# A change to a kernel

A Trainium2 kernel in raw Bass. Each change is traced through the code before it is run; then its result is given, and at the end why.

## The inputs

From the reference program:

~~~python
kernel_name = 'mk_gnn_ffn_d1_gnn_r8_0b0455'
~~~

The reference program's inputs, by name, type and shape:

~~~text
x: float32 [1250, 768]
src: int32 [20000]
dst: int32 [20000]
L0_gnn_W_fc: float32 [64, 64]
L0_gnn_attn_l: float32 [12, 64]
L0_gnn_attn_r: float32 [12, 64]
L0_gnn_W_res: float32 [64, 64]
L0_ffn_gate_w: float32 [32, 768]
L0_ffn_W1: float32 [32, 768, 256]
L0_ffn_b1: float32 [32, 256]
L0_ffn_W2: float32 [32, 256, 256]
L0_ffn_b2: float32 [32, 256]
L0_ffn_W3: float32 [32, 256, 256]
L0_ffn_b3: float32 [32, 256]
L0_ffn_Wl: float32 [32, 256, 768]
L0_ffn_bl: float32 [32, 768]
~~~

## The kernel

This version passes the check below. Parts that the changes do not touch are left out, as marked.

~~~python
from contextlib import ExitStack
import concourse.bass as bass
from concourse import mybir
ALU = mybir.AluOpType
ACT = mybir.ActivationFunctionType
AX = mybir.AxisListType
F32 = mybir.dt.float32
BF16 = mybir.dt.bfloat16
F16 = mybir.dt.float16
I32 = mybir.dt.int32
U32 = mybir.dt.uint32
RMAX = bass.bass_isa.ReduceOp.max
P = 128
SLOPE = 0.2
LN_EPS = 1e-5
GSIZE = 2
WIN = 48
CRING = 8
WSTEP = CRING // GSIZE
WRING = 2
SRING = 4
ACAST = 6
BIAS1 = 6
NEG = 4
WSLOTS = 4
MAX_RANGE = 80.0
MAX_COUNT = 256.0
FAR = 8192.0
class Chain:
    def __init__(self, eng, sem):
        self.eng, self.sem, self.n = eng, sem, 0
    def link(self, ins):
        ins.then_inc(self.sem, 1)
        self.n = self.n + 1
        self.eng.wait_ge(self.sem, self.n)
def at_col(a, i):
    return a[:, i:i + 1] if isinstance(i, int) else a[:, bass.ds(i, 1)]
def at_mid(a, i):
    return a[:, i] if isinstance(i, int) else a[:, bass.ds(i, 1)].squeeze(1)
def run(eng, n, body, chain=None, links=0, first=False):
    n0 = chain.n if chain else 0
    if first:
        body(0, False)
    with eng.Fori(int(first), n - 1) as q:
        if chain:
            chain.n = n0 + q * links
        body(q, False)
    if chain:
        chain.n = n0 + (n - 1) * links
    body(n - 1, True)
def gnn_moe_kernel(nc, x, src, dst, W_fc, attn_l, attn_r, W_res, gate_w,
                   W1, b1, W2, b2, W3, b3, Wl, bl, out, h2_dram, y_dram, res_dram):
    N, F = x.shape
    H, D = attn_l.shape
    E = src.shape[0]
    NX, _, HID = W1.shape
    NT = -(-N // P)
    NP = NT * P
    LAST = N - (NT - 1) * P
    C6 = F // P
    HC = HID // P
    ET = E // P
    EREM = E - ET * P
    ETP = 160
    ET1 = ETP - P
    NG = ETP // GSIZE
    CW = NP + WIN
    KW = NT * WIN
    D1 = D + 1
    ITS = [(0, NT // 2), (NT // 2, NT)]
    PART = NT // 2 * P
    MORE = -(-N // WIN)
    OT = 2 * N // P
    assert NT == 10 and F == 768 and H == 12 and D == 64 and NX == 32 and HID == 256
    with ExitStack() as ctx:
        def sb(name, shape, dt=F32):
            return ctx.enter_context(nc.sbuf_tensor(name, shape, dt))
        def sem(name):
            return ctx.enter_context(nc.semaphore(name))
        banks = [ctx.enter_context(nc.psum_tensor(f"bank{i}", [P, 512], F32)) for i in range(6)]
        duo = ctx.enter_context(nc.psum_tensor("duo", [P, 2, 512], F32))
        ft = sb("ft", [P, NT * H * D1])
        xp_mem = sb("xp_mem", [P, 2 * 1950 + 1300])
# ... lines 84 to 94 left out
        cbf = cbf_mem[:, :].bitcast(BF16).rearrange("p (t n) -> p t n", t=NT)
# ... lines 96 to 102 left out
        mask, nmask = [], []
        off = 0
        for lo, hi in ITS:
# ... lines 106 to 110 left out
        def bias_bank(t, i):
            return banks[(1 + 2 * (t % 3) + i) % 6][:, 0:F // 2]
# ... lines 113 to 123 left out
        YR = 4
        ypair = [agg[:, 2 * F * i:2 * F * (i + 1)] for i in range(YR)]
        xres = [[ft[:, F * (4 + 2 * k + i):F * (5 + 2 * k + i)] for i in range(2)] for k in range(2)]
        def carve(mem, at_float, shape, dt=F32, parts=P):
            n = 1
            for d in shape:
                n *= d
            a = mem[0:parts, at_float:at_float + n]
            if dt != F32:
                a = a.bitcast(dt)
            if len(shape) > 1:
                names = "abcd"[:len(shape)]
                a = a.rearrange(f"p ({' '.join(names)}) -> p {' '.join(names)}",
                                **{c: d for c, d in zip(names[:-1], shape)})
            return a
# ... lines 139 to 184 left out
        before = sb("before", [P, P], BF16)
# ... lines 186 to 201 left out
        a12 = sb("a12", [P, NT, 2 * H])
# ... lines 203 to 221 left out
        a2b = sb("a2b", [P, NP])
# ... lines 223 to 239 left out
        slot_g = sb("slot_g", [P, NX], I32)
        gi = [sb(f"gi{i}", [P, 1], I32) for i in range(WSLOTS)]
        so = [sb(f"so{i}", [P, 1], I32) for i in range(2)]
        (const_ready, pool_chain, dve_chain, edges_zeroed, edges_in, gnnw_zeroed, gnnw_in, small_in,
         edges_float, edges_turned, lo_ready, lo_spread, key_ready, oha_ready, ohb_ready, window_done,
         window_added, counts_ready, bd_turned, bd_ready, bda_done, bda_ready, var1_ready, sd1_ready, var2_ready, sd2_ready, h_ready, h_turned, hT_ready,
         ft_done, ft_ready, res_copied, red_ready, allr_ready, fa_ready, e_made, e_ready, a2_turned, a2T_ready,
         small_turned, smallT_ready, a2m_ready, a2_spread, a2b_ready, compared, mask_ready, x_made, hi_ready,
         rest_made, mid_ready, xp_ready, sums_done, t2_ready, sums_added, x1_ready, h2_ready, h2_turned,
         h2T_ready, logits_done, logits_read, ex_in, ex_lg, ex_made, ex_ready, m_ready, rank_done, gm_ready, gm_turned,
         gmT_ready, sl_ready, slots_done, slots_ready, bias_done, base_ready, xg_zeroed, xg_turned, xgT_a,
         xgT_d, l1_done, g1_ready, l2_done, g2_ready, l3_done, z_ready, l4a_done, l4_done, ya_ready,
         yd_ready, gathers_begun, scatters_begun, neg_ready, ft_free, rden_ready, scaled, maxed, maxed_index, counts_added, counts_zeroed, const2_ready, far_ready, far_all_ready, flag1_ready, more_step, flag2_ready, wide_step, attention_done, rank_max_ready, rank_all_ready, flag3_ready, extra_step, ex_in_w, ex_in_x, ex_out,
         sum_ready, out_done) = [sem(n) for n in (
             "const_ready pool_chain dve_chain edges_zeroed edges_in gnnw_zeroed gnnw_in small_in "
             "edges_float edges_turned lo_ready lo_spread key_ready oha_ready ohb_ready window_done "
             "window_added counts_ready bd_turned bd_ready bda_done bda_ready var1_ready sd1_ready var2_ready sd2_ready h_ready h_turned hT_ready "
             "ft_done ft_ready res_copied red_ready allr_ready fa_ready e_made e_ready a2_turned a2T_ready "
             "small_turned smallT_ready a2m_ready a2_spread a2b_ready compared mask_ready x_made hi_ready "
             "rest_made mid_ready xp_ready sums_done t2_ready sums_added x1_ready h2_ready h2_turned "
             "h2T_ready logits_done logits_read ex_in ex_lg ex_made ex_ready m_ready rank_done gm_ready gm_turned "
             "gmT_ready sl_ready slots_done slots_ready bias_done base_ready xg_zeroed xg_turned xgT_a "
             "xgT_d l1_done g1_ready l2_done g2_ready l3_done z_ready l4a_done l4_done ya_ready "
             "yd_ready gathers_begun scatters_begun neg_ready ft_free rden_ready scaled maxed maxed_index counts_added counts_zeroed const2_ready far_ready far_all_ready flag1_ready more_step flag2_ready wide_step attention_done rank_max_ready rank_all_ready flag3_ready extra_step ex_in_w ex_in_x ex_out "
             "sum_ready out_done").split()]
        x_in = [sem(f"x_in{i}") for i in range(2)]
        res_out = [sem(f"res_out{i}") for i in range(2)]
        xr_in = [sem(f"xr_in{i}") for i in range(2)]
        h2_out = [sem(f"h2_out{i}") for i in range(2)]
        w_in = [sem(f"w_in{i}") for i in range(WSLOTS)]
        xg_in = [sem(f"xg_in{i}") for i in range(WSLOTS)]
        y_out = [sem(f"y_out{i}") for i in range(2)]
        ypair_in = [sem(f"ypair_in{i}") for i in range(YR)]
        MK = 8 + 5 * NG
        WH = 17
        W0, WT = 4, 6 + WH * H
        XS = 58
        X0, XK = XS + 4 * 2 * NT + 5, 20
        block = ctx.enter_context(nc.Block())
        def rows(t):
            return LAST if t == NT - 1 else P
        def chunks(a, c):
            n = a.shape[-1] // P
            return a.rearrange("p (q c) -> p c q", c=n)[:, c, :]
        @block.sync
        def _(sp):
# ... lines 286 to 316 left out
            def load_expert(e, s):
                for tile, w in ((w1s, W1), (w2s, W2), (w3s, W3), (wls, Wl)):
                    w_e = w[e] if isinstance(e, int) else w[bass.ds(e, 1), :, :].squeeze(0)
                    sp.dma_start(tile[s].rearrange("p c m -> p (c m)"),
                                 w_e.rearrange("(p c) m -> p (c m)", p=P)).then_inc(w_in[s], 16)
            sp.wait_ge(smallT_ready, 2)
            load_expert(0, 0)
            for i in range(2):
                sp.wait_ge(res_out[i], 16 * (NT // 2))
            sp.wait_ge(ft_free, 1)
            for t in range(NT + 1):
                if t == 2:
                    sp.wait_ge(attention_done, 1)
                if t >= 2:
                    sp.wait_ge(x1_ready, t - 1)
# ... lines 332 to 371 left out
        def _(pool):
# ... lines 373 to 408 left out
            def parts(h, s):
                pool.wait_ge(xp_ready, h + 1)
                for b in range(2):
                    g.tensor_tensor(x12[:, :, b, :], at_mid(ft4.rearrange("p t h e -> p h t e"), h),
                                    at_mid(e12[:, b].rearrange("p t h -> p h t"), h).unsqueeze(2)
                                    .broadcast_to([P, NT, D1]), ALU.mult).then_inc(x_made, 1)
                pool.wait_ge(hi_ready, h + 1)
                g.tensor_tensor(x12, x12, xp[s][:, :, 0], ALU.subtract).then_inc(rest_made, 1)
                pool.wait_ge(mid_ready, h + 1)
                g.tensor_tensor(xp[s][:, :, 2], x12, xp[s][:, :, 1], ALU.subtract).then_inc(xp_ready, 1)
# ... lines 419 to 428 left out
            pool.sem_inc(ft_free, 1)
            pool.wait_ge(rden_ready, 1)
            with pool.Fori(0, NT) as t:
                g.tensor_tensor(at_mid(base, t).rearrange("p (h e) -> p h e", h=H), at_mid(agg4, t)[:, :, 0:D],
                                at_mid(rden, t).unsqueeze(2).broadcast_to([P, H, D]), ALU.mult)\
                    .then_inc(scaled, 1)
            for i in range(2):
                pool.wait_ge(h2_out[i], 16 * (NT // 2))
# ... lines 437 to 443 left out
            def gather(e, b):
                ch.link(g.tensor_copy(gi[b][:, :], at_col(slot_g, e)))
                pool.sem_inc(gathers_begun, 1)
                g.indirect_dma_start(xg[b], None, h2_dram, bass.IndirectOffsetOnAxis(gi[b][:, 0:1], 0),
                                     bounds_check=token_bound, oob_is_err=False).then_inc(xg_in[b], 16)
            def scatter(e, b):
                ch.link(g.tensor_copy(so[b][:, :], at_col(slot_s, e)))
                pool.wait_ge(ya_ready, e + 1)
                pool.wait_ge(yd_ready, e + 1)
                pool.sem_inc(scatters_begun, 1)
                g.indirect_dma_start(y_dram, bass.IndirectOffsetOnAxis(so[b][:, 0:1], 0), ys[b], None,
                                     bounds_check=row_bound, oob_is_err=False).then_inc(y_out[b], 16)
            for s in range(WSLOTS):
                gather(s, s)
            def group(q, last):
                for s in range(WSLOTS):
                    e = q * WSLOTS + s
                    if not last:
                        pool.wait_ge(xg_turned, e + 1)
                        gather(e + WSLOTS, s)
                    pool.wait_ge(y_out[s % 2], q * 32 + 16 * (s // 2))
                    scatter(e, s % 2)
            pool.wait_ge(rank_max_ready, 1)
            g.partition_all_reduce(rank_all[:, :], rank_max[:, :], P, RMAX).then_inc(rank_all_ready, 1)
            run(pool, NX // WSLOTS, group, ch, 2 * WSLOTS, first=True)
            pool.wait_ge(flag3_ready, 1)
            with pool.If(pool.value_load(flags[0:1, 2:3]) > 0):
                g.iota(iota_o, pattern=[[1, OT]], base=0, channel_multiplier=0,
                       allow_small_or_imprecise_dtypes=True).then_inc(extra_step, 1)
                pool.wait_ge(y_out[0], NX // 2 * 16)
                with pool.Fori(0, OT) as j:
                    pool.wait_ge(extra_step, j * XK + (X0 + 1))
                    g.tensor_copy(gi[0][:, :], at_col(ov_g, j)).then_inc(extra_step, 1)
                    pool.wait_ge(extra_step, j * XK + (X0 + 2))
                    g.tensor_copy(so[0][:, :], at_col(ov_s, j)).then_inc(extra_step, 1)
                    pool.wait_ge(extra_step, j * XK + (X0 + 3))
                    pool.sem_inc(gathers_begun, 1)
                    g.indirect_dma_start(xg[0], None, h2_dram, bass.IndirectOffsetOnAxis(gi[0][:, 0:1], 0),
                                         bounds_check=token_bound, oob_is_err=False).then_inc(ex_in_x, 16)
                    pool.wait_ge(extra_step, j * XK + (X0 + XK - 1))
                    pool.sem_inc(scatters_begun, 1)
                    g.indirect_dma_start(y_dram, bass.IndirectOffsetOnAxis(so[0][:, 0:1], 0), ys[0], None,
                                         bounds_check=row_bound, oob_is_err=False).then_inc(ex_out, 16)
                    pool.wait_ge(ex_out, j * 16 + 16)
                    pool.sem_inc(extra_step, 2)
        @block.vector
        def _(dve):
            v = nc.vector
            ch = Chain(dve, dve_chain)
            link = ch.link
            dve.sem_inc(window_added, WRING)
            dve.sem_inc(compared, 2 * NT)
            dve.sem_inc(sums_added, SRING)
            dve.wait_ge(edges_in, 16 * 6)
            v.tensor_copy(edges_f[:, 0:2, :], edges[:, 0:2, :]).then_inc(edges_float, 1)
            v.tensor_copy(edges_f[0:ET1, 2:4, :], edges[0:ET1, 2:4, :]).then_inc(edges_float, 1)
            dve.wait_ge(edges_float, 2)
            v.tensor_reduce(tmin[:, 0:1], edges_f[:, 1, :], AX.X, ALU.min).then_inc(edges_float, 1)
            v.tensor_reduce(tmin[0:ET1, 1:2], edges_f[0:ET1, 3, :], AX.X, ALU.min).then_inc(edges_float, 1)
            dve.wait_ge(edges_turned, 1)
            link(v.tensor_copy(lo_row[0:1, :], banks[1][0:1, 0:ETP]))
            link(v.tensor_reduce(lo_min[0:1, :], lo_row[0:1, :].rearrange("p (g k) -> p g k", k=GSIZE),
                                 AX.X, ALU.min))
            v.tensor_copy(lo_int[0:1, :], lo_min[0:1, :]).then_inc(lo_ready, 1)
# ... lines 508 to 518 left out
            link(v.scalar_tensor_tensor(key[:, :], jt_f[:, :], float(WIN), dd[:, :], ALU.mult, ALU.add))
            v.tensor_reduce(far[:, :], pen[:, :], AX.X, ALU.max).then_inc(far_ready, 1)
            v.tensor_tensor(key[:, :], key[:, :], pen[:, :], ALU.add).then_inc(key_ready, 1)
            dve.wait_ge(bd_turned, 1)
# ... lines 523 to 528 left out
            dve.wait_ge(const_ready, 1)
            def one_hot_rows(q, part):
                n = CRING // 2
                r0 = part * n
                dve.wait_ge(window_done, q * WSTEP + (part + 1) * (WSTEP // 2))
                v.tensor_tensor(oha[:, r0:r0 + n, :], iota_p[:, :].unsqueeze(1).broadcast_to([P, n, P]),
                                (jp_h[:, q * CRING + r0:q * CRING + r0 + n] if isinstance(q, int) else
                                 jp_h[:, bass.ds(q * CRING + r0, n)]).unsqueeze(2).broadcast_to([P, n, P]),
                                ALU.is_equal).then_inc(oha_ready, n)
            def one_hot_columns(q, part, i):
                r = part * CRING // 2 + i
                v.tensor_scalar(ohb[:, r, :], iota_k[:, :], at_col(key, q * CRING + r), None,
                                ALU.is_equal).then_inc(ohb_ready, 1)
            def add_window(q, part, i):
                w = part * WSTEP // 2 + i
                gq = q * WSTEP + w
                lo = dve.value_load(at_col(lo_int[0:1, :], gq), min_val=0, max_val=N - 1)
                dve.wait_ge(window_done, gq + (WSTEP + 1))
                dve.wait_ge(window_added, gq + WRING)
                v.tensor_tensor(c32[:, :, bass.ds(lo, WIN)], c32[:, :, bass.ds(lo, WIN)],
                                banks[w % WRING][:, 0:KW].rearrange("p (t n) -> p t n", t=NT), ALU.add)\
                    .then_inc(window_added, 1)
# ... lines 551 to 564 left out
            def norm(t, xin, hout, var_ready, sd_ready, done, meanwhile=None):
                for i in range(2):
                    link(v.bn_stats(bns[:, i, :], xin[:, i * F // 2:(i + 1) * F // 2]))
                dve.wait_ge(done, t)
                link(v.bn_aggr(mv[:, :], bns[:, :, :]))
                v.tensor_scalar(ve[:, :], mv[:, 1:2], LN_EPS, None, ALU.add).then_inc(var_ready, 1)
                if meanwhile:
                    meanwhile()
                dve.wait_ge(sd_ready, t + 1)
                link(v.reciprocal(rstd[:, :], sd[:, :]))
                v.tensor_scalar(hout, xin, mv[:, 0:1], rstd[:, 0:1], ALU.subtract, ALU.mult).then_inc(done, 1)
            def norm1(t, s, q):
                dve.wait_ge(x_in[s], q * 16 + 16)
                dve.wait_ge(h_turned, t + 1)
                norm(t, xt[s], ht[s], var1_ready, sd1_ready, h_ready)
            def copy_sums(t):
                s = t % 2
                if t >= 2:
                    dve.wait_ge(res_out[s], t // 2 * 16)
                dve.wait_ge(ft_done, t * 2 + 2)
                v.tensor_copy(rt[s][:, 0:512], banks[4][:, :]).then_inc(res_copied, 1)
                v.tensor_copy(rt[s][:, 512:F], banks[5][:, 0:F - 512]).then_inc(res_copied, 1)
                v.tensor_copy(a12[:, t], banks[5][:, 256:256 + 2 * H]).then_inc(res_copied, 1)
# ... lines 588 to 592 left out
            QT = ETP // CRING // NT
# ... lines 594 to 607 left out
            dve.wait_ge(window_added, NG + WRING)
            dve.wait_ge(far_all_ready, 1)
            v.tensor_copy(flags[0:1, 0:1], far_all[0:1, :]).then_inc(flag1_ready, 1)
            dve.wait_ge(flag1_ready, 1)
            with dve.If(dve.value_load(flags[0:1, 0:1]) > 0):
                with dve.Fori(0, MORE) as p_:
                    n = p_ * MK
                    for i, make in enumerate((
# ... lines 616 to 623 left out
                            lambda: v.tensor_tensor(key[:, :], key[:, :], pen, ALU.add))):
                        dve.wait_ge(more_step, n + (i + 1))
                        make().then_inc(more_step, 1)
                    with dve.Fori(0, NG) as gq:
                        m = n + gq * 5
                        dve.wait_ge(more_step, m + 9)
                        v.tensor_tensor(oha[:, 0:GSIZE, :], iota_p[:, :].unsqueeze(1).broadcast_to([P, GSIZE, P]),
                                        jp_h[:, bass.ds(gq * GSIZE, GSIZE)].unsqueeze(2)
                                        .broadcast_to([P, GSIZE, P]), ALU.is_equal).then_inc(more_step, 1)
                        for r in range(GSIZE):
                            v.tensor_scalar(ohb[:, r, :], iota_k[:, :], at_col(key, gq * GSIZE + r), None,
                                            ALU.is_equal).then_inc(more_step, 1)
                        lo = dve.value_load(at_col(lo_int[0:1, :], gq), min_val=0, max_val=N)
                        dve.wait_ge(more_step, m + 13)
                        v.tensor_tensor(c32[:, :, bass.ds(lo, WIN)], c32[:, :, bass.ds(lo, WIN)],
                                        banks[0][:, 0:KW].rearrange("p (t n) -> p t n", t=NT), ALU.add)\
                            .then_inc(more_step, 1)
                dve.wait_ge(more_step, 1 + MORE * MK)
            dve.sem_inc(counts_added, 1)
            dve.wait_ge(res_copied, 3 * NT)
            v.tensor_reduce(red[:, 0:1], a12[:, :, 0:H], AX.XY, ALU.max).then_inc(red_ready, 1)
            link(v.tensor_scalar(na1[:, :, :], a12[:, :, 0:H], -1.0, None, ALU.mult))
            v.tensor_reduce(red[:, 1:2], na1[:, :, :], AX.XY, ALU.max).then_inc(red_ready, 1)
            v.tensor_reduce(degree[:, ACAST:NT], c32[:, ACAST:NT, 0:NP], AX.X, ALU.add)\
                .then_inc(counts_ready, NT - ACAST)
# ... lines 649 to 652 left out
            link(v.tensor_scalar(fa[:, 0], sA[:, :, :], 1.0 - SLOPE, 0.0, ALU.mult, ALU.min))
            v.tensor_scalar(fa[:, 1], sA[:, :, :], SLOPE - 1.0, 0.0, ALU.mult, ALU.min).then_inc(fa_ready, 1)
            v.tensor_copy(cbf[:, ACAST:NT, :], c32[:, ACAST:NT, 0:NP]).then_inc(counts_ready, 1)
            dve.wait_ge(small_turned, 1)
            v.tensor_copy(gateT[:, :, :], banks[3][:, 0:C6 * NX].rearrange("p (c n) -> p c n", c=C6))\
# ... lines 658 to 660 left out
            dve.wait_ge(counts_ready, NT + 1)
            v.tensor_reduce(red[:, 2:3], degree[:, :], AX.X, ALU.max).then_inc(red_ready, 1)
            dve.wait_ge(allr_ready, 2)
            link(v.tensor_tensor(flag_f[:, 0:1], allr[0:1, 0:1], allr[0:1, 1:2], ALU.add))
            link(v.tensor_scalar(flag_f[:, 1:2], flag_f[:, 0:1], MAX_RANGE, None, ALU.is_gt))
            link(v.tensor_scalar(flag_f[:, 2:3], allr[0:1, 2:3], MAX_COUNT, None, ALU.is_gt))
            link(v.tensor_tensor(flag_f[:, 3:4], flag_f[:, 1:2], flag_f[:, 2:3], ALU.max))
            v.tensor_copy(flags[0:1, 1:2], flag_f[:, 3:4]).then_inc(flag2_ready, 1)
            dve.wait_ge(flag2_ready, 1)
            dve.wait_ge(e_ready, 1)
            for i in range(2):
                dve.wait_ge(res_out[i], 16 * (NT // 2))
            def masks(h, i, add):
                lo, hi = ITS[i]
                dve.wait_ge(a2b_ready, h * 4 + (2 if i == 0 else 4))
                dve.wait_ge(sums_done, h * NT + (ITS[0][1] if i == 0 else NT))
                for jt in range(NT):
                    v.scalar_tensor_tensor(mask[i][:, jt, :], a2b[:, lo * P:hi * P], at_col(na1[:, jt, :], h),
                                           cbf[:, jt, lo * P:hi * P], ALU.is_ge, ALU.mult).then_inc(compared, 1)
                    if jt in (4, 7, 9):
                        add((4, 7, 9).index(jt))
                dve.wait_ge(compared, h * (2 * NT) + (2 * NT + (i + 1) * NT))
                v.tensor_tensor(nmask[i][:, NEG:NT], mask[i][:, NEG:NT], cbf[:, NEG:NT, lo * P:hi * P],
                                ALU.subtract).then_inc(mask_ready, 1)
                add(3)
                add(4)
            def add_sum(h, s, t):
                r = (s * NT + t) % SRING
                dve.wait_ge(t2_ready, h * NT + (t + 1))
                v.scalar_tensor_tensor(at_mid(agg4[:, t], h), banks[r][:, 0:D1], at_col(f12[:, 0, t, :], h),
                                       t2[:, r, :], ALU.mult, ALU.subtract).then_inc(sums_added, 1)
            def heads(hh, last):
                for s in range(2):
                    h = hh * 2 + s
                    masks(h, 1, lambda t: add_sum(h, s, t))
                    if last and s == 1:
                        for t in range(NT // 2, NT):
                            add_sum(h, s, t)
                    else:
                        masks(h + 1, 0, lambda t: add_sum(h, s, NT // 2 + t))
            wide = dve.value_load(flags[0:1, 1:2])
            with dve.If(wide < 1):
                for i, (lo, hi) in enumerate(ITS):
                    v.tensor_scalar(nmask[i][:, 0:NEG], cbf[:, 0:NEG, lo * P:hi * P], -1.0, None, ALU.mult)\
                        .then_inc(neg_ready, 1)
                masks(0, 0, lambda jt: None)
                run(dve, H // 2, heads)
                dve.wait_ge(sums_added, SRING + H * NT)
            with dve.Else():
                with dve.Fori(0, NT) as t:
# ... lines 711 to 719 left out
                    with dve.Fori(0, H) as h:
# ... lines 721 to 732 left out
                        dve.wait_ge(wide_step, c + 7)
                        v.tensor_reduce(m_row[:, :], p_row, AX.X, ALU.max).then_inc(wide_step, 1)
                        dve.wait_ge(wide_step, c + 8)
                        v.tensor_scalar(e_row, e_row, m_row[:, 0:1], 0.0, ALU.subtract, ALU.min)\
# ... lines 737 to 750 left out
            link(v.tensor_scalar(rden[:, :, :], agg4[:, :, :, D], 1e-37, None, ALU.max))
            v.reciprocal(rden[:, :, :], rden[:, :, :]).then_inc(rden_ready, 1)
            def x1_norm(t, s, q):
                bt = at_mid(base, t)
                dve.wait_ge(xr_in[s], q * 32 + 32)
                dve.wait_ge(scaled, t + 1)
                link(v.tensor_tensor(bt, bt, xres[1][s], ALU.add))
                v.scalar_tensor_tensor(bt, bt, 0.0, xres[0][s], ALU.max, ALU.add).then_inc(x1_ready, 1)
                dve.wait_ge(x1_ready, t + 1)
                dve.wait_ge(h2_turned, t + 1)
                dve.wait_ge(h2_out[s], q * 16)
                norm(t, bt, xg[s], var2_ready, sd2_ready, h2_ready,
                     (lambda: largest(t - 2)) if t >= 2 else None)
            def largest(t):
                dve.wait_ge(logits_read, t + 1)
                v.max(mx8[:, t, :], lg[:, t, :]).then_inc(maxed, 1)
                dve.wait_ge(maxed, t + 1)
                v.max_index(ix8[:, t, :], mx8[:, t, :], lg[:, t, :]).then_inc(maxed_index, 1)
# ... lines 769 to 823 left out
            def add_biases(ts):
                for t in ts:
                    dve.wait_ge(bias_done, t + 1)
                    for i in range(2):
                        v.tensor_tensor(base[:, t, i * F // 2:(i + 1) * F // 2],
                                        base[:, t, i * F // 2:(i + 1) * F // 2], bias_bank(t, i), ALU.add)\
                            .then_inc(base_ready, 1)
            add_biases(range(BIAS1))
            def turn(e, b):
                dve.wait_ge(xg_turned, e + 1)
                v.tensor_copy(xgT[b][:, 3:6, :], duo[:, 1, 0:3 * P].rearrange("p (c n) -> p c n", c=3))\
                    .then_inc(xgT_d, 1)
# ... lines 836 to 850 left out
            with dve.If(dve.value_load(flags[0:1, 2:3]) > 0):
                step = [1]
                def then(ins):
                    ins.then_inc(extra_step, 1)
                    step[0] += 1
                    dve.wait_ge(extra_step, step[0])
# ... lines 857 to 904 left out
                with dve.Fori(0, OT) as j:
# ... lines 906 to 917 left out
                    for i in range(2):
                        v.tensor_scalar(ys[0][:, i * F // 2:(i + 1) * F // 2], banks[4 + i][:, 0:F // 2],
                                        at_col(ov_v[:, 1, :], j), None, ALU.mult).then_inc(extra_step, 1)
                dve.wait_ge(extra_step, X0 + OT * XK + 1)
            add_biases(range(BIAS1, NT))
            dve.wait_ge(base_ready, 2 * NT)
            for t in range(NT):
                dve.wait_ge(ypair_in[t % YR], 16 * (t // YR + 1))
                for k in range(2):
                    ins = v.tensor_tensor(base[0:rows(t), t, :], base[0:rows(t), t, :],
                                          ypair[t % YR][0:rows(t), F * k:F * (k + 1)], ALU.add)
                    if k == 0:
                        link(ins)
                    else:
                        ins.then_inc(sum_ready, 1)
        @block.scalar
        def _(act):
            a = nc.scalar
            def deviation(t, var_ready, sd_ready):
                act.wait_ge(var_ready, t + 1)
                a.activation(sd[:, :], ve[:, :], ACT.Sqrt).then_inc(sd_ready, 1)
            deviation(0, var1_ready, sd1_ready)
            def tiles1(q, last):
                for s in range(2):
                    t = q * 2 + s
                    act.wait_ge(h_turned, t + 3)
                    for i in range(2):
                        a.activation(hTt[s][:, 3 * i:3 * i + 3, :],
                                     duo[:, i, 0:3 * P].rearrange("p (c n) -> p c n", c=3), ACT.Copy)\
                            .then_inc(hT_ready, 1)
                    if not (last and s == 1):
# ... lines 949 to 955 left out
            run(act, NT // 2, tiles1)
            act.wait_ge(counts_added, 1)
            for jt in range(ACAST):
                a.activation(cbf[:, jt, :], c32[:, jt, 0:NP], ACT.Copy, accum_out=degree[:, jt:jt + 1])\
                    .then_inc(counts_ready, 1)
            act.wait_ge(fa_ready, 1)
            for b in range(2):
                a.activation(e12[:, b], a12[:, :, 0:H], ACT.Exp, bias=nA[:, b:b + 1],
                             scale=1.0 if b == 0 else SLOPE).then_inc(e_made, 1)
            a.activation(f12[:, :, :, :].rearrange("p b t h -> p (b t h)"),
                         fa[:, :, :, :].rearrange("p b t h -> p (b t h)"), ACT.Exp).then_inc(e_made, 1)
            act.wait_ge(a2_turned, 1)
            for i in range(3):
                n = min(512, NP - 512 * i)
                a.activation(a2T[:, 512 * i:512 * i + n], banks[i][0:H, 0:n], ACT.Copy).then_inc(a2T_ready, 1)
            act.wait_ge(e_made, 3)
            act.sem_inc(e_ready, 1)
            act.wait_ge(a2T_ready, 3)
            def pick(h):
                act.wait_ge(a2_spread, h)
                a.activation(a2m[:, :], a2T[:, :], ACT.Copy, scale=at_col(ident[0:H, :], h)).then_inc(a2m_ready, 1)
            def spread0(h):
                act.wait_ge(a2_spread, h + 1)
                act.wait_ge(compared, h * (2 * NT) + NT)
                a.activation(a2b[:, 0:512], banks[4][:, :], ACT.Copy).then_inc(a2b_ready, 1)
                a.activation(a2b[:, 512:PART], duo[:, 0, 0:PART - 512], ACT.Copy).then_inc(a2b_ready, 1)
            def spread1(h):
                act.wait_ge(compared, h * (2 * NT) + 2 * NT)
                a.activation(a2b[:, PART:1024], duo[:, 0, PART - 512:512], ACT.Copy).then_inc(a2b_ready, 1)
                a.activation(a2b[:, 1024:NP], duo[:, 1, 0:NP - 1024], ACT.Copy).then_inc(a2b_ready, 1)
            def high(h, s):
                act.wait_ge(x_made, h * 2 + 2)
                act.wait_ge(sums_done, h * NT)
                a.activation(xp[s][:, :, 0], x12, ACT.Copy).then_inc(hi_ready, 1)
            def middle(h, s):
                act.wait_ge(rest_made, h + 1)
                a.activation(xp[s][:, :, 1], x12, ACT.Copy).then_inc(mid_ready, 1)
            def second_sums(h, s, ts):
                for t in ts:
                    r = (s * NT + t) % SRING
                    act.wait_ge(sums_done, h * NT + (t + 1 + NT))
                    a.activation(t2[:, r, :], banks[r][:, D1:2 * D1], ACT.Copy,
                                 scale=at_col(f12[:, 1, t, :], h)).then_inc(t2_ready, 1)
            def heads(hh, last):
                for s in range(2):
                    h = hh * 2 + s
                    more = not (last and s == 1)
                    if more:
                        spread0(h + 1)
                        high(h + 1, 1 - s)
                    second_sums(h, s, range(0, NT // 2))
                    if more:
                        middle(h + 1, 1 - s)
                        spread1(h + 1)
                        if not (last and s == 0):
                            pick(h + 2)
                    second_sums(h, s, range(NT // 2, NT))
            pick(0)
            high(0, 0)
            spread0(0)
            middle(0, 0)
            spread1(0)
            act.wait_ge(flag2_ready, 1)
            with act.If(act.value_load(flags[0:1, 1:2]) < 1):
                pick(1)
                run(act, H // 2, heads)
            with act.Else():
                act.wait_ge(wide_step, 2)
                for i in range(3):
                    n = min(512, NP - 512 * i)
                    a.activation(a2T[:, 512 * i:512 * i + n], banks[i][0:H, 0:n], ACT.Copy).then_inc(wide_step, 1)
                with act.Fori(0, NT) as t:
                    with act.Fori(0, H) as h:
                        c = t * WT + h * WH + (W0 + 7)
                        act.wait_ge(wide_step, c)
                        a.activation(a2m[:, :], a2T[:, :], ACT.Copy, scale=at_col(ident[0:H, :], h))\
                            .then_inc(wide_step, 1)
# ... lines 1033 to 1035 left out
            def tiles2(q, last):
                for s in range(2):
                    t = q * 2 + s
                    if not (last and s == 1):
                        deviation(t + 1, var2_ready, sd2_ready)
                    act.wait_ge(h2_turned, t + 3)
                    for i in range(2):
                        a.activation(xgT[s][:, 3 * i:3 * i + 3, :],
                                     duo[:, i, 0:3 * P].rearrange("p (c n) -> p c n", c=3), ACT.Copy)\
                            .then_inc(h2T_ready, 1)
                    act.wait_ge(logits_done, t + 1)
                    a.activation(at_mid(lg, t), banks[4 + s][:, 0:NX], ACT.Copy).then_inc(logits_read, 1)
# ... lines 1048 to 1058 left out
            def turn(e, b):
                act.wait_ge(xg_turned, e + 1)
                a.activation(xgT[b][:, 0:3, :], duo[:, 0, 0:3 * P].rearrange("p (c n) -> p c n", c=3), ACT.Copy)\
                    .then_inc(xgT_a, 1)
            def gelu1(e, b):
                for m in range(HC):
                    act.wait_ge(l1_done, e * 2 + (m + 1))
                    a.activation(hid[0][b][:, m, :], banks[m][:, 0:P], ACT.Gelu,
                                 bias=at_col(bT[:, 0, m, :], e)).then_inc(g1_ready, 1)
            def group(q, last):
                for s in range(WSLOTS):
# ... lines 1070 to 1073 left out
                    for m in range(HC):
                        act.wait_ge(l2_done, e * 2 + (m + 1))
                        a.activation(hid[1][b][:, m, :], banks[2 + m][:, 0:P], ACT.Gelu,
                                     bias=at_col(bT[:, 1, m, :], e)).then_inc(g2_ready, 1)
                    if more:
                        gelu1(e + 1, 1 - b)
                    act.wait_ge(l4a_done, e + 1)
                    act.wait_ge(y_out[b], q * 32 + 16 * (s // 2))
                    a.activation(ys[b][:, 0:F // 2], banks[4][:, 0:F // 2], ACT.Copy,
                                 scale=at_col(slot_v[:, 1, :], e)).then_inc(ya_ready, 1)
            turn(0, 0)
            gelu1(0, 0)
            run(act, NX // WSLOTS, group, first=True)
            act.wait_ge(flag3_ready, 1)
            with act.If(act.value_load(flags[0:1, 2:3]) > 0):
                with act.Fori(0, OT) as j:
# ... lines 1090 to 1098 left out
        def _(pe):
            T = nc.tensor
# ... lines 1101 to 1121 left out
            def windows(q, part):
                for w in range(part * WSTEP // 2, (part + 1) * WSTEP // 2):
                    pe.wait_ge(window_added, q * WSTEP + (w + 1))
                    for k in range(GSIZE):
                        r = w * GSIZE + k
                        pe.wait_ge(oha_ready, q * CRING + (r + 1))
                        pe.wait_ge(ohb_ready, q * CRING + (r + 1))
                        ins = T.matmul(banks[w % WRING][:, 0:KW], oha[:, r, :], ohb[:, r, :],
                                       start=(k == 0), stop=(k == GSIZE - 1))
                    ins.then_inc(window_done, 1)
            pe.wait_ge(bda_ready, 1)
            def transposes(tile, done):
                for c in range(C6):
                    ins = T.transpose(duo[:, c // 3, P * (c % 3):P * (c % 3) + P],
                                      tile(c), ident[:, :])
                ins.then_inc(done, 1)
# ... lines 1138 to 1187 left out
            def spread(h):
                pe.wait_ge(a2m_ready, h + 1)
                pe.wait_ge(a2b_ready, h * 4)
                T.matmul(banks[4][:, :], ones_f[0:H, :], a2m[:, 0:512], start=True, stop=True)
                T.matmul(duo[:, 0, :], ones_f[0:H, :], a2m[:, 512:1024], start=True, stop=True)
                T.matmul(duo[:, 1, 0:NP - 1024], ones_f[0:H, :], a2m[:, 1024:NP], start=True, stop=True)\
                    .then_inc(a2_spread, 1)
            def heads(hh, last):
                for s in range(2):
                    h = hh * 2 + s
                    if not (last and s == 1):
                        spread(h + 1)
                    pe.wait_ge(xp_ready, h + 2)
                    for i, (lo, hi) in enumerate(ITS):
                        pe.wait_ge(mask_ready, h * 2 + (i + 1))
                        for t in range(lo, hi):
                            r = (s * NT + t) % SRING
                            pe.wait_ge(sums_added, h * NT + (t + 1))
                            cols = slice((t - lo) * P, (t - lo + 1) * P)
                            for jt in range(NT):
                                both = 2 if jt < NEG else 1
                                for k in range(3):
                                    T.matmul(banks[r][:, 0:both * D1], mask[i][:, jt, cols],
                                             xp[s][:, jt, k, 0:both].rearrange("p b e -> p (b e)"),
                                             start=(jt == 0 and k == 0), stop=False)
                            for jt in range(NT):
                                for k in range(3):
                                    ins = T.matmul(banks[r][:, D1:2 * D1], nmask[i][:, jt, cols],
                                                   xp[s][:, jt, k, 1, :], start=False,
                                                   stop=(jt == NT - 1 and k == 2))
                            ins.then_inc(sums_done, 1)
# ... lines 1219 to 1255 left out
            def tiles2(q, last):
                for s in range(2):
                    t = q * 2 + s
                    pe.wait_ge(h2_ready, t + 1)
                    pe.wait_ge(h2T_ready, t * 2)
                    transposes(lambda c: chunks(xg[s], c), h2_turned)
                    pe.wait_ge(h2T_ready, t * 2 + 2)
                    pe.wait_ge(logits_read, q * 2)
                    for c in range(C6):
                        ins = T.matmul(banks[4 + s][:, 0:NX], xgT[s][:, c, :], gateT[:, c, :],
                                       start=(c == 0), stop=(c == C6 - 1))
                    ins.then_inc(logits_done, 1)
# ... lines 1268 to 1287 left out
            def biases(ts):
                for t in ts:
                    if t >= 3:
                        pe.wait_ge(base_ready, 2 * (t - 2))
                    for i in range(2):
                        ins = T.matmul(bias_bank(t, i), gmT[:, t * P:(t + 1) * P],
                                       bln[:, i * F // 2:(i + 1) * F // 2], start=True, stop=True)
                    ins.then_inc(bias_done, 1)
            biases(range(BIAS1))
            pe.wait_ge(base_ready, 2 * BIAS1)
            def turn(e, q, s):
                pe.wait_ge(xg_in[s], q * 16 + 16)
                pe.wait_ge(xgT_a, e)
                pe.wait_ge(xgT_d, e)
                transposes(lambda c: chunks(xg[s], c), xg_turned)
            def layer1(e, s, b, m, q):
                if m == 0:
                    pe.wait_ge(w_in[s], q * 64 + 64)
                    pe.wait_ge(xgT_a, e + 1)
                    pe.wait_ge(xgT_d, e + 1)
                pe.wait_ge(g1_ready, e * 2 + (m - 1) if not isinstance(e, int) or e > 0 else 0)
                for c in range(C6):
                    ins = T.matmul(banks[m][:, 0:P], chunks(w1s[s][:, c, :], m), xgT[b][:, c, :],
                                   start=(c == 0), stop=(c == C6 - 1))
                ins.then_inc(l1_done, 1)
            def layer(w, xin, done):
                for m in range(HC):
                    for c in range(HC):
                        ins = T.matmul(banks[2 + m][:, 0:P], chunks(w[:, c, :], m), xin[:, c, :],
                                       start=(c == 0), stop=(c == HC - 1))
                    ins.then_inc(done, 1)
# ... lines 1319 to 1384 left out
_INS = ['x', 'src', 'dst', 'L0_gnn_W_fc', 'L0_gnn_attn_l', 'L0_gnn_attn_r', 'L0_gnn_W_res', 'L0_ffn_gate_w',
        'L0_ffn_W1', 'L0_ffn_b1', 'L0_ffn_W2', 'L0_ffn_b2', 'L0_ffn_W3', 'L0_ffn_b3', 'L0_ffn_Wl', 'L0_ffn_bl']
_DEBUG = False
def kernel(**inputs):
# ... lines 1389 to 1394 left out
    for name in _INS:
        a = _np.ascontiguousarray(inputs[name])
        arrays[f"in_{name}"] = a
        args.append(nc.dram_tensor(f"in_{name}", a.shape, _mybir.dt.from_np(a.dtype), kind="ExternalInput").ap())
    n, f = inputs['x'].shape
    padded = -(-n // 128) * 128
    out = nc.dram_tensor("out", (n, f), _mybir.dt.float32, kind="ExternalOutput").ap()
    kind = "ExternalOutput" if _DEBUG else "Internal"
    h2 = nc.dram_tensor("h2", (padded, f), _mybir.dt.float32, kind=kind).ap()
    y = nc.dram_tensor("y", (2 * padded, f), _mybir.dt.float32, kind=kind).ap()
    res = nc.dram_tensor("res", (padded, f), _mybir.dt.float32, kind=kind).ap()
# ... lines 1406 to 1409 left out
~~~

## The check

Each version is built for the chip and then run in the instruction-level simulator with its race detector on. The run must end, and the outputs must be finite and agree with the reference within bounds. A version can fail by a data race, a semaphore race, a deadlock, NaN or inf, wrong values, a read of memory that it has not written, or a refusal by the build. The simulator fills memory that was never written with NaN and refuses most reads of bytes that still belong to an earlier tile.

## Change 1, to the kernel above

~~~diff
--- before.py
+++ after.py
@@ -21,7 +21,9 @@
 SRING = 4
 ACAST = 6
 BIAS1 = 6
-NEG = 4
+SIGN0 = 4
+SIGNM = 7
+NEG = 2
 WSLOTS = 4
 MAX_RANGE = 80.0
 MAX_COUNT = 256.0
@@ -68,6 +70,7 @@
     KW = NT * WIN
     D1 = D + 1
     ITS = [(0, NT // 2), (NT // 2, NT)]
+    NS = NT - SIGN0
     PART = NT // 2 * P
     MORE = -(-N // WIN)
     OT = 2 * N // P
@@ -249,7 +252,7 @@
          h2T_ready, logits_done, logits_read, ex_in, ex_lg, ex_made, ex_ready, m_ready, rank_done, gm_ready, gm_turned,
          gmT_ready, sl_ready, slots_done, slots_ready, bias_done, base_ready, xg_zeroed, xg_turned, xgT_a,
          xgT_d, l1_done, g1_ready, l2_done, g2_ready, l3_done, z_ready, l4a_done, l4_done, ya_ready,
-         yd_ready, gathers_begun, scatters_begun, neg_ready, ft_free, rden_ready, scaled, maxed, maxed_index, counts_added, counts_zeroed, const2_ready, far_ready, far_all_ready, flag1_ready, more_step, flag2_ready, wide_step, attention_done, rank_max_ready, rank_all_ready, flag3_ready, extra_step, ex_in_w, ex_in_x, ex_out,
+         yd_ready, gathers_begun, scatters_begun, neg_ready, signs_begun, signed, multiplied, cut, ft_free, rden_ready, scaled, maxed, maxed_index, counts_added, counts_zeroed, const2_ready, far_ready, far_all_ready, flag1_ready, more_step, flag2_ready, wide_step, attention_done, rank_max_ready, rank_all_ready, flag3_ready, extra_step, ex_in_w, ex_in_x, ex_out,
          sum_ready, out_done) = [sem(n) for n in (
              "const_ready pool_chain dve_chain edges_zeroed edges_in gnnw_zeroed gnnw_in small_in "
              "edges_float edges_turned lo_ready lo_spread key_ready oha_ready ohb_ready window_done "
@@ -260,7 +263,7 @@
              "h2T_ready logits_done logits_read ex_in ex_lg ex_made ex_ready m_ready rank_done gm_ready gm_turned "
              "gmT_ready sl_ready slots_done slots_ready bias_done base_ready xg_zeroed xg_turned xgT_a "
              "xgT_d l1_done g1_ready l2_done g2_ready l3_done z_ready l4a_done l4_done ya_ready "
-             "yd_ready gathers_begun scatters_begun neg_ready ft_free rden_ready scaled maxed maxed_index counts_added counts_zeroed const2_ready far_ready far_all_ready flag1_ready more_step flag2_ready wide_step attention_done rank_max_ready rank_all_ready flag3_ready extra_step ex_in_w ex_in_x ex_out "
+             "yd_ready gathers_begun scatters_begun neg_ready signs_begun signed multiplied cut ft_free rden_ready scaled maxed maxed_index counts_added counts_zeroed const2_ready far_ready far_all_ready flag1_ready more_step flag2_ready wide_step attention_done rank_max_ready rank_all_ready flag3_ready extra_step ex_in_w ex_in_x ex_out "
              "sum_ready out_done").split()]
         x_in = [sem(f"x_in{i}") for i in range(2)]
         res_out = [sem(f"res_out{i}") for i in range(2)]
@@ -492,7 +495,7 @@
             ch = Chain(dve, dve_chain)
             link = ch.link
             dve.sem_inc(window_added, WRING)
-            dve.sem_inc(compared, 2 * NT)
+            dve.sem_inc(compared, 2 * SIGN0)
             dve.sem_inc(sums_added, SRING)
             dve.wait_ge(edges_in, 16 * 6)
             v.tensor_copy(edges_f[:, 0:2, :], edges[:, 0:2, :]).then_inc(edges_float, 1)
@@ -674,12 +677,21 @@
                 lo, hi = ITS[i]
                 dve.wait_ge(a2b_ready, h * 4 + (2 if i == 0 else 4))
                 dve.wait_ge(sums_done, h * NT + (ITS[0][1] if i == 0 else NT))
-                for jt in range(NT):
+                for jt in range(SIGN0):
                     v.scalar_tensor_tensor(mask[i][:, jt, :], a2b[:, lo * P:hi * P], at_col(na1[:, jt, :], h),
                                            cbf[:, jt, lo * P:hi * P], ALU.is_ge, ALU.mult).then_inc(compared, 1)
-                    if jt in (4, 7, 9):
-                        add((4, 7, 9).index(jt))
-                dve.wait_ge(compared, h * (2 * NT) + (2 * NT + (i + 1) * NT))
+                    if jt == 2:
+                        add(0)
+                n = (h * 2 + i) * 2
+                for b, (j0, j1) in enumerate(((SIGN0, SIGNM), (SIGNM, NT))):
+                    dve.wait_ge(signed, h * (2 * NS) + (2 * NS + i * NS + j1 - SIGN0))
+                    v.tensor_tensor(mask[i][:, j0:j1], mask[i][:, j0:j1], cbf[:, j0:j1, lo * P:hi * P],
+                                    ALU.mult).then_inc(multiplied, 1)
+                    add(1 + b)
+                    dve.wait_ge(multiplied, n + (b + 1))
+                    v.tensor_scalar(mask[i][:, j0:j1], mask[i][:, j0:j1], 0.0, None, ALU.max).then_inc(cut, 1)
+                dve.wait_ge(compared, h * (2 * SIGN0) + (2 * SIGN0 + (i + 1) * SIGN0))
+                dve.wait_ge(cut, n + 2)
                 v.tensor_tensor(nmask[i][:, NEG:NT], mask[i][:, NEG:NT], cbf[:, NEG:NT, lo * P:hi * P],
                                 ALU.subtract).then_inc(mask_ready, 1)
                 add(3)
@@ -933,6 +945,7 @@
         @block.scalar
         def _(act):
             a = nc.scalar
+            act.sem_inc(signed, 2 * NS)
             def deviation(t, var_ready, sd_ready):
                 act.wait_ge(var_ready, t + 1)
                 a.activation(sd[:, :], ve[:, :], ACT.Sqrt).then_inc(sd_ready, 1)
@@ -976,11 +989,13 @@
                 a.activation(a2m[:, :], a2T[:, :], ACT.Copy, scale=at_col(ident[0:H, :], h)).then_inc(a2m_ready, 1)
             def spread0(h):
                 act.wait_ge(a2_spread, h + 1)
-                act.wait_ge(compared, h * (2 * NT) + NT)
+                act.wait_ge(compared, h * (2 * SIGN0) + SIGN0)
+                act.wait_ge(signed, h * (2 * NS) + NS)
                 a.activation(a2b[:, 0:512], banks[4][:, :], ACT.Copy).then_inc(a2b_ready, 1)
                 a.activation(a2b[:, 512:PART], duo[:, 0, 0:PART - 512], ACT.Copy).then_inc(a2b_ready, 1)
             def spread1(h):
-                act.wait_ge(compared, h * (2 * NT) + 2 * NT)
+                act.wait_ge(compared, h * (2 * SIGN0) + 2 * SIGN0)
+                act.wait_ge(signed, h * (2 * NS) + 2 * NS)
                 a.activation(a2b[:, PART:1024], duo[:, 0, PART - 512:512], ACT.Copy).then_inc(a2b_ready, 1)
                 a.activation(a2b[:, 1024:NP], duo[:, 1, 0:NP - 1024], ACT.Copy).then_inc(a2b_ready, 1)
             def high(h, s):
@@ -996,20 +1011,39 @@
                     act.wait_ge(sums_done, h * NT + (t + 1 + NT))
                     a.activation(t2[:, r, :], banks[r][:, D1:2 * D1], ACT.Copy,
                                  scale=at_col(f12[:, 1, t, :], h)).then_inc(t2_ready, 1)
+            def signs(h, i, jts):
+                lo, hi = ITS[i]
+                for jt in jts:
+                    a.activation(mask[i][:, jt, :], a2b[:, lo * P:hi * P], ACT.Sign,
+                                 bias=at_col(a12[:, jt, 0:H], h)).then_inc(signed, 1)
+            def part(h, s, i, sign_h, sign_i, work):
+                t = i * (NT // 2)
+                if sign_h is not None:
+                    act.wait_ge(a2b_ready, sign_h * 4 + (2 if sign_i == 0 else 4))
+                    act.wait_ge(sums_done, sign_h * NT + (ITS[0][1] if sign_i == 0 else NT))
+                    act.sem_inc(signs_begun, 1)
+                    signs(sign_h, sign_i, range(SIGN0, SIGNM))
+                second_sums(h, s, (t,))
+                if sign_h is not None:
+                    signs(sign_h, sign_i, range(SIGNM, NT))
+                second_sums(h, s, (t + 1, t + 2))
+                for k, do in enumerate(work):
+                    do()
+                    if k < 2:
+                        second_sums(h, s, (t + 3 + k,))
+                second_sums(h, s, range(t + 3 + min(2, len(work)), t + 5))
             def heads(hh, last):
                 for s in range(2):
                     h = hh * 2 + s
                     more = not (last and s == 1)
+                    part(h, s, 0, h, 1, [lambda: spread0(h + 1), lambda: high(h + 1, 1 - s)] if more else [])
                     if more:
-                        spread0(h + 1)
-                        high(h + 1, 1 - s)
-                    second_sums(h, s, range(0, NT // 2))
-                    if more:
-                        middle(h + 1, 1 - s)
-                        spread1(h + 1)
+                        work = [lambda: spread1(h + 1), lambda: middle(h + 1, 1 - s)]
                         if not (last and s == 0):
-                            pick(h + 2)
-                    second_sums(h, s, range(NT // 2, NT))
+                            work.append(lambda: pick(h + 2))
+                        part(h, s, 1, h + 1, 0, work)
+                    else:
+                        part(h, s, 1, None, None, [])
             pick(0)
             high(0, 0)
             spread0(0)
@@ -1017,6 +1051,9 @@
             spread1(0)
             act.wait_ge(flag2_ready, 1)
             with act.If(act.value_load(flags[0:1, 1:2]) < 1):
+                act.wait_ge(a2b_ready, 4)
+                act.wait_ge(neg_ready, 2)
+                signs(0, 0, range(SIGN0, NT))
                 pick(1)
                 run(act, H // 2, heads)
             with act.Else():
~~~

### Trace

1. Hunks in order.
 - Constants: `SIGN0 = 4`, `SIGNM = 7`, `NEG` 4 to 2; `NS = NT - SIGN0` = 6.
 - Four semaphores: `signs_begun signed multiplied cut`, in the tuple and in the string.
 - DVE: the opening credit on `compared` goes from 20 to 8.
 - DVE `masks`: compares only jt 0..3; jt 4..6 and 7..9 are multiplied in place by `cbf`, then cut at 0; `add` calls move.
 - ACT: credit `signed` += 12; `spread0`/`spread1` thresholds.
 - ACT: new `signs` and `part`, `heads` rewritten, `signs(0, 0, ...)` before the loop.

2. Names. Both lists insert the four names after `neg_ready`, in the same order, so unpacking stays aligned. The printed names come to about 117 plus 22 in lists; four more stay under the 256 on the core, of which some are reserved. `signs_begun` is only incremented in the printed lines, so it can hold nothing up.

3. `NEG` = 2. Does every consumer follow? For jt<2, PE uses `both` = 2, so columns D1..2D1 receive mask·x2, and `nmask` = -cbf adds -cbf·x2. For jt 2..9, `nmask[NEG:NT]` = mask - cbf. The two sum to the same quantity. The preset writes `nmask[i][:, 0:NEG]` and the per-head write `NEG:NT`; all ten columns are covered.

4. Arithmetic. Old mask: (a2b >= -a1)·cbf. New: Sign(a2b + a1)·cbf, then max with 0. The bias `at_col(a12[:, jt, 0:H], h)` is [P,1], and `na1` is exactly -a12, so the sign agrees. A tie gives 0 instead of cbf; at zero argument both branches of the leaky slope have equal exponentials, so moving the edge to the other branch changes nothing beyond rounding. ±1 is exact at any float width. Could padding be NaN? `red` takes a max over the `0:H` half of `a12`, all rows included, and `e12` takes an exp of the same half; a NaN there would already spoil the passing exp. That closes it for the bias.

5. `compared` counts. Credit 8. `masks(0,0)` ends at 12, and its wait is 0 + 8 + 4 = 12. `masks(0,1)`: 16. `masks(11,1)`: 88 + 8 + 8 = 104 = 8 + 24·4. `spread0(1)` needs 12, so the first-half compares of head 0 have finished reading a2b; `spread1(1)` needs 16, the second-half ones. For h = 0 they need 4 and 8, which the credit gives.

6. `signed` counts. Credit 12, issued first on ACT. `signs(0,0)` brings 18; DVE waits 15 for jt 4..6 and 18 for 7..9. i = 1: 21, 24. h = 1, i = 0: 27, 30. ACT order is (0,0), (0,1), (1,0), ..., (11,1), three then three, the order DVE takes. Last: 132 + 12 + 6 + 6 = 156 = 12 + 24·6. `spread0(1)` needs 18 and `spread1(1)` 24, so a2b is not overwritten under a sign read. Only ACT increments `signed`, so no other increment can satisfy these waits.

7. DVE in-place chain. n = (2h+i)·2; the b = 0 multiply makes `multiplied` n+1, waited before its cut; b = 1 gives n+2. The `nmask` read waits `cut` n+2 and `compared`. For (0,1) n = 2: waits 3, 4, 4; values 3, 4, 4. All DVE read-after-writes carry a semaphore; by the Trainium skill the pipeline drain does not order data. The in-place operands coincide exactly, with no shifted overlap, so the two-port split does no harm. Shapes [P,3,640] match `cbf[:, 4:7, lo*P:hi*P]`.

8. Can ACT overwrite a mask PE still reads? The wait for (h,1) is `sums_done` 10h+10 and for (h+1,0) it is 10(h+1)+5, the same as DVE's own. `second_sums` waits h·10+t+1+10, so the counter carries a credit of 10 (its line is left out). Thus (1,0) at 15 means five sums of head 0, all users of mask[0]. Those sums come after `mask_ready`, hence after DVE's cut and `nmask` reads.

9. First signs have no `sums_done` wait. Is the mask memory free? `mask` placement is left out. ACT waits `a2b_ready` 4, whose copies follow `a2_spread`, a PE matmul after all earlier PE work, and matmuls complete in program order. `neg_ready` 2 follows DVE's `e_ready` and `res_out` waits, so ACT inherits everything DVE knew before its own first mask write, apart from the credit value of `sums_done`. a2b read by ACT itself is covered by `a2b_ready` 4.

10. Deadlock, head 0. ACT: signs(0,1) first three need `a2b_ready` 4 and `sums_done` 10: present. t2 for t = 0 needs 11; PE needs `mask_ready` 1, from masks(0,0), which needs `signed` 18: present; `spread(1)` on PE needs pick(1), issued earlier. DVE add(0) after jt 2 needs t2 1: follows. Then `signed` 21 is already met; add(1), add(2) need t2 for t = 1, 2, issued after signs 7..9. PE t = 4 needs `sums_added` 5 = 4 + one add. ACT spread0(1), t = 3, high(1), t = 4 proceed. mask_ready 2 precedes add(3), add(4).

11. Second half. signs(1,0) need `a2b_ready` 6, made by spread0(1), and 15 sums: met. t = 5 needs `mask_ready` 2: no cycle. spread1(1) needs `compared` 16, made in masks(0,1). t = 8 needs `sums_added` 9, adds 0..4, issued before masks(1,0). t = 9 needs add 5, which is add(0) of masks(1,0) with t2 for t = 5 issued. middle(1) waits on Pool after high(1), already issued. pick(2) now comes after t = 9, but PE consumes it only in head 1's `spread(2)`, after all head 0 sums.

12. Middle and end. A middle head repeats this with values shifted by 10, 8, 12 and 4. h = 10: two work items, spread1(11) and middle(11), and `second_sums` covers 5, 6, 7, 8, 9. h = 11: signs(11,1), empty work, t = 0, 1, 2, then 3, 4; second half 5..9 without signs. DVE matches with masks(11,1), then adds 5..9. Every t2 is made once, in order.

13. t2 and banks. t2 slot r is rewritten only after `sums_done` for t, which PE gave after `sums_added` t+1, so the add of t-4 has finished. DVE reads bank r only after `t2_ready`, hence after ACT. No bank conflict is added. The wide branch uses none of the new counters in the printed lines.

14. Weighing. All thresholds agree at first, middle and last trips, and no cycle was found. The riskiest access is ACT's first write of `mask[0]` in `signs(0, 0, ...)`, closed by `act.wait_ge(neg_ready, 2)` with `a2b_ready` 4. What remains is the unprinted placement of the masks. The forecast is a pass.

Verdict before the run: it passes the check (chance of passing: 86 in 100).

### Result

The version passed the check.

## Why change 1 passed

A near version failed with a data race:

~~~text
RaceCondition: Single-core race (core 0)
READ(a2b) without proper synchronization with prior op WRITE(a2b) which is Activation instruction #65, but this READ is only synchronized with Activation instructions through #64.
Prior Instruction I-4646 : ACT Activation wait:S[signed]>=6 out=[dt.float32@a2b_set:[[1280, 128], [1, 512]]] in=[dt.float32@bank4_set:[[512, 128], [1, 512]], 0, 1, 0] func=ActivationFunctionType.Copy  update:S[a2b_ready]++1
[cut]
~~~

From that version to this one:

~~~diff
--- before.py
+++ after.py
@@ -1052,4 +1052,5 @@
             act.wait_ge(flag2_ready, 1)
             with act.If(act.value_load(flags[0:1, 1:2]) < 1):
+                act.wait_ge(a2b_ready, 4)
                 act.wait_ge(neg_ready, 2)
                 signs(0, 0, range(SIGN0, NT))
~~~

The weakest place is ACT's first read of `a2b`. The change makes ACT a reader of the buffer that ACT itself fills in `spread0(0)` and `spread1(0)`. Before the change, DVE did the compares in `masks`, behind `dve.wait_ge(a2b_ready, ...)`.

Now `act.wait_ge(a2b_ready, 4)` stands before `signs(0, 0, range(SIGN0, NT))`. The two spreads make four copies, each with one increment, so 4 means that all have completed. Later calls of `signs`, the second half of head 0 included, are covered inside `part` by `act.wait_ge(a2b_ready, sign_h * 4 + ...)`.

The near version lacked only that first line. Its message names as the earlier access an ACT copy out of `bank4` under `S[signed]>=6`, which is the first copy of `spread0(0)`: `h * (2 * NS) + NS` is 6 at h = 0. The read was ordered only through Activation #64, while the copy is #65. The reader is cut from the message; it is likely a `Sign` of `signs(0, 0, ...)`. `act.wait_ge(neg_ready, 2)` stood in both versions and did not cover the copy.

The deciding rule follows from the message and the one-line diff together: off TensorE, queue order on one engine does not order a read after a write. The Trainium skill's page on VectorE agrees, reporting a ScalarE accumulator output read stale as the next instruction's `scale`.

The trace in hindsight. Step 9 decided it: it named ACT's own read of `a2b` and closed it with `a2b_ready` 4, the line the near version lacks. Step 14 misplaced the weight: it named ACT's first write of `mask[0]` as the riskiest access, while the near version, which kept `neg_ready` 2, failed at a read of `a2b`.

One slip, in step 2: "about 117" single semaphores. The printed list holds 115 before the change; with 22 in lists and four new ones that makes 141, still under the 256 on the core, of which some are reserved.

The recounted thresholds hold: `compared` ends at 104, `signed` at 156, and `multiplied` for (0,1) is waited at 3 and 4.

Steps 8, 10 and 11 lean on left-out credits of `sums_done` and `xp_ready`, and step 9 on the left-out placement of `mask`. The pass settles these doubts for the simulator; a chip run is not run.

To carry over. When work moves to the engine that also writes its input, check that a wait or an explicit drain on this engine covers the write before the first read, ahead of the loop as well as inside it.
